# A change to a kernel

A Trainium2 kernel in raw Bass. Each change is traced through the code before it is run; then its result is given, and at the end why.

## The inputs

The reference program's inputs, by name, type and shape:

~~~text
x: float32 [6250, 128]
src: int32 [200000]
dst: int32 [200000]
L0_gnn_w: float32 [256, 128]
L0_gnn_a: float32 [128, 1]
L1_gnn_W: float32 [128, 128]
L1_gnn_A_left: float32 [4, 32, 1]
L1_gnn_A_right: float32 [4, 32, 1]
L1_gnn_residual_projection: float32 [128, 128]
~~~

## The kernel

This version passes the check below. Parts that the changes do not touch are left out, as marked.

~~~python
from contextlib import ExitStack
import concourse.bass as bass
from concourse import mybir
F32 = mybir.dt.float32
BF16 = mybir.dt.bfloat16
I32 = mybir.dt.int32
U32 = mybir.dt.uint32
ALU = mybir.AluOpType
ACT = mybir.ActivationFunctionType
AX = mybir.AxisListType
RMAX = bass.bass_isa.ReduceOp.max
P = 128
# ... lines 13 to 23 left out
W_T = 36
# ... lines 25 to 58 left out
GX = 7
# ... lines 60 to 79 left out
def bin_windows(nc, k, PQ, rows, wide_rows, src_rows, X, x, src, dst, e0):
    NB, RING, E = NBK, 3, dst.shape[0]
    LANE_G, BLK_G, SUB_B, SUB_T, SPREADS = 8, 7, 7, 6, 4
    HALF, LATE = W_T // 2, 8
    EARLY = W_T - LATE
    SAME, FIRST, SECOND = 37 * W_T, FIRST_WINDOWS, 4
    F32R = mybir.dt.float32r
    with Stage(nc) as ctx:
# ... lines 88 to 91 left out
        s = {n: ctx.semaphore("bin_" + n) for n in (
            "keyed", "chain", "spread", "key_spread", "onehot", "same", "base", "base_summed", "picked", "ranked",
            "rank_summed", "rank_spread", "away", "lanes", "late_lanes", "payload", "slots", "raw", "turned", "bytes", "x_turned",
            "x_in_sbuf", "const", "product", "high", "rest", "low")}
# ... lines 96 to 125 left out
        with nc.Block() as block:
# ... lines 127 to 152 left out
            def _(dve):
# ... lines 154 to 200 left out
                def place(n):
# ... lines 202 to 204 left out
                    by = [P, EARLY, P // LANE_G, LANE_G]
                    nc.vector.tensor_tensor(
                        lanes[:, 0:EARLY].rearrange("p t (u v) -> p t u v", v=LANE_G),
                        k.iota_b[:].rearrange("p (u v) -> p u v", v=LANE_G).unsqueeze(1).to_broadcast(by),
                        rank_b[:, 0:EARLY].unsqueeze(2).to_broadcast(by), ALU.is_equal).then_inc(s["lanes"], 1)
# ... lines 210 to 238 left out
            def _(pe):
# ... lines 240 to 296 left out
                def project(n):
                    pe.wait_ge(s["x_in_sbuf"], n + 1)
                    if n >= 2:
                        pe.wait_ge(s["low"], n - 1)
                    nc.tensor.matmul(prod[:, n % 2, 0:2 * C], xt[:, n % 2, :], k.w0, start=True, stop=False, skip_group_check=True
                                     ).then_inc(s["product"], 1)
                def take_off(n):
                    if n == 0:
                        pe.wait_ge(s["const"], 1)
                    pe.wait_ge(s["high"], n + 1)
                    nc.tensor.matmul(prod[:, n % 2, 0:2 * C], negated[:], PQ[:, n, 0, :], start=False, stop=True, skip_group_check=True
# ... lines 308 to 323 left out
            def _(act):
# ... lines 325 to 342 left out
                def measure_ranks(n):
                    if n >= 1:
                        act.wait_ge(s["late_lanes"], n)
                    for t in range(LATE):
                        ins = nc.scalar.activation(far[:, t, :], k.iota_b[:], ACT.Abs, scale=-1.0,
                                                   bias=rank_sum[:, n % 2, EARLY + t:EARLY + t + 1])
                    ins.then_inc(s["away"], 1)
                def place_late(n):
# ... lines 351 to 353 left out
                    nc.scalar.activation(lanes[:, EARLY:W_T], far[:], ACT.Relu, scale=-1.0, bias=k.one_col[:]).then_inc(s["late_lanes"], 1)
                def spread_rank(n):
# ... lines 356 to 358 left out
                    nc.scalar.copy(rank_b[:, 0:EARLY], rank_sum[:, n % 2, 0:EARLY].unsqueeze(2).to_broadcast([P, EARLY, LANE_G])
# ... lines 360 to 379 left out
                def take_high(n):
                    act.wait_ge(s["product"], n + 1)
                    nc.scalar.copy(PQ[:, n, 0, :], prod[:, n % 2, 0:2 * C]).then_inc(s["high"], 1)
                def take_low(n):
                    act.wait_ge(s["rest"], n + 1)
                    nc.scalar.copy(PQ[:, n, 1, :], prod[:, n % 2, 0:2 * C]).then_inc(s["low"], 1)
# ... lines 386 to 410 left out
def score_edges(nc, k, PQ, rows, lane_rows, X, e0, den_out, flag, edges):
    NB, PER = NBK, 13
    R = PAIRS * PER
    HOTS, EARLY, RING = 3, 3, 4
    F32R = mybir.dt.float32r
    def of(r):
        pair, step = divmod(r, PER)
# ... lines 418 to 422 left out
    with Stage(nc) as ctx:
# ... lines 424 to 427 left out
        s = {n: ctx.semaphore("sc_" + n) for n in (
            "const", "chain", "hot", "away", "late_hot", "z", "positive", "leaky", "dotted", "kept", "turned", "exp", "part_high", "part_rest", "part_middle", "parts", "staged", "lane_hot", "added", "opened",
# ... lines 430 to 458 left out
        def late_steps(r):
            pair, step = divmod(r, PER)
# ... lines 461 to 473 left out
        def items_through(group):
            pair, g = divmod(group, 7)
# ... lines 476 to 480 left out
        def slots(pair):
            first = (pair + 1) * PER
            if pair == PAIRS - 2:
                at = dict(keep=3, turn=4, exponent=5, stage=5, high=6, rest=6, middle=7, low=7)
                items = [8 + i // 2 for i in range(DEN)]
            elif pair == PAIRS - 1:
                at = dict(keep=2, turn=2, exponent=2, stage=1, high=2, rest=2, middle=2, low=2)
                items = [2 + i // LANES for i in range(DEN)]
            else:
                at = dict(keep=3, turn=4, exponent=6, stage=7, high=7, rest=8, middle=9, low=10)
# ... lines 491 to 497 left out
        with nc.Block() as block:
# ... lines 499 to 514 left out
            def _(dve):
                ch = Chain(dve, s["chain"])
                def make(r):
# ... lines 518 to 521 left out
                    early = min(w, EARLY)
# ... lines 523 to 544 left out
                def lane_hot(pair, i):
                    group = lane_group(pair, i)
                    o, b0 = den_items(pair)[i]
                    if o == 0 and group >= LANES:
                        dve.wait_ge(s["added"], items_through(group - LANES))
# ... lines 550 to 571 left out
                for r in range(LAST):
# ... lines 573 to 587 left out
                    for pair in due("low", r):
# ... lines 589 to 597 left out
            def _(pe):
                def gather(r):
# ... lines 600 to 604 left out
                    for u in range(0, w, 2):
                        v = min(2, w - u)
                        if u + v > EARLY:
# ... lines 608 to 635 left out
                def add(pair, i):
# ... lines 637 to 641 left out
                    for b in range(GX):
                        at = 3 * (b0 + b)
                        ins = nc.tensor.matmul(nps[:, at:at + 3], ohs[:, lane_group(pair, i) % LANES, b, o, :], ep[:, pair % 2, o, b0 + b, :],
                                               start=False, stop=False, skip_group_check=True)
                    ins.then_inc(s["added"], 1)
                pe.wait_ge(s["const"], 1)
                for r in range(LAST + 1):
# ... lines 649 to 657 left out
                    pair, step = divmod(r - 2, PER)
# ... lines 659 to 666 left out
            def _(act):
                def make(r):
# ... lines 669 to 673 left out
                    nc.scalar.activation(away[:, :, 0:nw, :], bytes_of(r)[:, EARLY, :, 0:nw, :], ACT.Abs,
# ... lines 675 to 678 left out
                    nc.scalar.activation(hot[:, r % HOTS, EARLY, :, 0:nw, :], away[:, :, 0:nw, :], ACT.Relu,
                                         bias=k.one_col[:, 0:1], scale=-1.0).then_inc(s["late_hot"], 1)
                def positive(r):
                    pair, step, b0, w, nw = of(r)
                    act.wait_ge(s["z"], r + 1)
                    if r >= RING:
                        of_pair, of_step = divmod(r - RING, PER)
# ... lines 686 to 706 left out
                def take_high(pair):
                    n0, nw = 2 * pair, (2 if pair < PAIRS - 1 else 1)
                    act.wait_ge(s["exp"], pair + 1)
                    if pair >= 2:
                        act.wait_ge(s["added"], (pair - 1) * DEN)
# ... lines 712 to 729 left out
                for r in range(LAST + 1):
                    if r + 1 < R and of(r + 1)[3] > EARLY:
# ... lines 732 to 742 left out
                    for pair in due("high", r):
# ... lines 744 to 751 left out
def layer0_sums(nc, k, parts, xs, den, src_rows, e0, X, S, mean_var):
    NB, PER = NBK, NBK // GX
    R = NB * PER
    RING, LOADS, KEPT, SPLIT, BANK, WIDENED = 4, 5, 3, 5, 4, 4
    BY_SCALAR = (2, 4, 6)
    F32R = mybir.dt.float32r
    with Stage(nc) as ctx:
# ... lines 759 to 762 left out
        s = {n: ctx.semaphore("l0_" + n) for n in (
            "chain", "scaled", "scaled_late", "part_high", "part_rest", "part_middle", "part_low",
            "hot", "staged", "lane", "lane_wide", "gathered", "messages", "late_messages", "high", "low", "late_wide", "added", "taken", "summed", "stats")}
# ... lines 766 to 769 left out
        lane, lane_wide = sb("lane", [P, KEPT, GX, P], BF16), sb("lane_wide", [P, KEPT, GX, P], F32R)
        lane_pairs = sb("lane_pairs", [P, 2, NB, 2], BF16)
        msg, halves = sb("messages", [P, KEPT, GX, C]), sb("message_halves", [P, KEPT, SPLIT, 2, C], F32R)
        stats, apart = sb("stats", [P, NB, 6]), sb("apart", [P, NB])
        gps = ps("gathered", [P, 2, 1024])
        acc = ps("acc", [P, 2, 512])
# ... lines 776 to 783 left out
        with nc.Block() as block:
            @block.sync
            def _(sp):
                for u in range(R):
                    n, g = divmod(u, PER)
# ... lines 789 to 795 left out
            def _(dve):
# ... lines 797 to 815 left out
                def weigh(t):
                    n, g = divmod(t, PER)
                    dve.wait_ge(s["gathered"], t + 1)
                    if t >= KEPT:
                        dve.wait_ge(s["low"], t - KEPT + 1)
                    nc.vector.tensor_tensor(msg[:, t % KEPT, 0:BANK], gps[:, t % 2, 0:BANK * P].rearrange("p (i c) -> p i c", i=BANK),
                                            e0[:, n, g * GX:g * GX + BANK].unsqueeze(2).to_broadcast([P, BANK, C]), ALU.mult
                                            ).then_inc(s["messages"], 1)
                def take_low(t):
                    dve.wait_ge(s["high"], t + 1)
                    nc.vector.tensor_tensor(halves[:, t % KEPT, :, 1, :], msg[:, t % KEPT, 0:SPLIT], halves[:, t % KEPT, :, 0, :],
                                            ALU.subtract).then_inc(s["low"], 1)
                def take(n):
                    dve.wait_ge(s["added"], (n + 1) * PER)
                    nc.vector.tensor_tensor(X[:, n, :], X[:, n, :], acc[:, n % 2, 0:C], ALU.add).then_inc(s["taken"], 1)
                def take_rest(n):
                    dve.wait_ge(s["taken"], n + 1)
                    nc.vector.tensor_tensor(X[:, n, :], X[:, n, :], acc[:, n % 2, C:2 * C], ALU.add).then_inc(s["summed"], 1)
                def measure(n):
                    dve.wait_ge(s["summed"], n + 1)
# ... lines 836 to 847 left out
                def find_lanes(t):
                    n, g = divmod(t, PER)
                    if t >= KEPT:
                        dve.wait_ge(s["lane_wide"], t - KEPT + 1)
# ... lines 852 to 887 left out
            def _(pool):
                def widen(t):
                    pool.wait_ge(s["lane"], t + 1)
                    if t >= 2:
                        pool.wait_ge(s["low"], t - 1)
                    if t >= KEPT:
                        pool.wait_ge(s["added"], t - KEPT + 1)
                    nc.gpsimd.tensor_copy(lane_wide[:, t % KEPT, 0:WIDENED], lane[:, t % KEPT, 0:WIDENED]).then_inc(s["lane_wide"], 1)
# ... lines 896 to 898 left out
            def _(pe):
                def gather(t):
                    n, g = divmod(t, PER)
# ... lines 902 to 904 left out
                    if t >= 2:
                        pe.wait_ge(s["messages"], t - 1)
# ... lines 907 to 912 left out
                def add_up(t):
                    n, g = divmod(t, PER)
                    pe.wait_ge(s["late_messages"], t + 1)
                    pe.wait_ge(s["lane_wide"], t + 1)
                    pe.wait_ge(s["late_wide"], t + 1)
                    if g == 0 and n >= 2:
                        pe.wait_ge(s["summed"], n - 1)
                    for i in range(SPLIT, GX):
                        nc.tensor.matmul(acc[:, n % 2, 0:C], lane_wide[:, t % KEPT, i, :].bitcast(F32), msg[:, t % KEPT, i, :],
                                         start=(g == 0 and i == SPLIT), stop=False, skip_group_check=True)
                    pe.wait_ge(s["low"], t + 1)
                    for i in range(SPLIT):
                        last = g == PER - 1 and i == SPLIT - 1
                        ins = nc.tensor.matmul(acc[:, n % 2, 0:2 * C], lane_wide[:, t % KEPT, i, :],
                                               halves[:, t % KEPT, i].rearrange("p h c -> p (h c)"), start=False, stop=last,
                                               skip_group_check=True)
                    ins.then_inc(s["added"], 1)
                for t in range(-2, R):
                    if t + 2 < R:
                        gather(t + 2)
                    if t >= 0:
                        add_up(t)
            @block.scalar
            def _(act):
# ... lines 937 to 946 left out
                def weigh_late(t):
                    n, g = divmod(t, PER)
                    act.wait_ge(s["gathered"], t + 1)
                    if t >= KEPT:
                        act.wait_ge(s["added"], t - KEPT + 1)
                    for i in range(BANK, GX):
                        b = g * GX + i
                        ins = nc.scalar.activation(msg[:, t % KEPT, i, :], gps[:, t % 2, i * P:(i + 1) * P], ACT.Copy,
                                                   scale=e0[:, n, b:b + 1])
                    ins.then_inc(s["late_messages"], 1)
                def take_high(t):
                    act.wait_ge(s["messages"], t + 1)
                    act.wait_ge(s["late_messages"], t + 1)
                    nc.scalar.copy(halves[:, t % KEPT, :, 0, :], msg[:, t % KEPT, 0:SPLIT]).then_inc(s["high"], 1)
                def widen_late(t):
                    act.wait_ge(s["lane"], t + 1)
                    if t >= KEPT:
                        act.wait_ge(s["added"], t - KEPT + 1)
                    nc.scalar.copy(lane_wide[:, t % KEPT, WIDENED:GX], lane[:, t % KEPT, WIDENED:GX]).then_inc(s["late_wide"], 1)
# ... lines 966 to 995 left out
def place_of_rows(k, got, S, u):
# ... lines 997 to 1000 left out
    turn, slot = divmod(u - LOADS_1 - AHEAD_1, LOADS_1)
    return got[:, slot], k.rows_loaded[slot], 16 * (turn + 2)
def load_rows(sp, k, got, S, wide_rows, u):
    b, g = divmod(u, NBK // GX)
# ... lines 1005 to 1007 left out
def norm_and_project(nc, k, X, mean_var, hp, R, got, S, wide_rows):
    NB, PER = NBK, 3
    HW, W = C + 2 * HEADS, 2 * C + 2 * HEADS
    G = -(-NB // PER)
    with Stage(nc) as ctx:
# ... lines 1013 to 1016 left out
        s = {n: ctx.semaphore("np_" + n) for n in (
            "chain", "deviation", "normed", "turned", "turned_in_sbuf", "product", "high", "kept", "rest", "middle", "low")}
# ... lines 1019 to 1027 left out
        with nc.Block() as block:
# ... lines 1029 to 1033 left out
            def _(dve):
# ... lines 1035 to 1038 left out
                    ins.then_inc(s["normed"], 1)
                def take_rest(g):
                    dve.wait_ge(s["high"], g + 1)
                    if g >= 2:
                        dve.wait_ge(s["low"], g - 1)
                    nc.vector.tensor_tensor(rest[:, g % 2, 0:count(g), :], product(g), hp[:, blocks(g), 0, :], ALU.subtract
                                            ).then_inc(s["rest"], 1)
                def take_low(g):
                    dve.wait_ge(s["middle"], g + 1)
                    nc.vector.tensor_tensor(hp[:, blocks(g), 2, :], rest[:, g % 2, 0:count(g), :], hp[:, blocks(g), 1, :],
                                            ALU.subtract).then_inc(s["low"], 1)
                ch.link(nc.vector.tensor_scalar(dev[:], mean_var[:, :, 1], LN_EPS, None, ALU.add))
                nc.vector.memset(R[:, NB:, :], 0.0)
                dve.wait_ge(s["deviation"], 1)
                ch.link(nc.vector.reciprocal(rstd[:], dev[:]))
                norm(0)
                norm(1)
                for g in range(G + 1):
                    if g + 2 < G:
                        norm(g + 2)
                    if g < G:
                        take_rest(g)
                    if g >= 1:
                        take_low(g - 1)
            @block.tensor
            def _(pe):
                def turn(g):
                    pe.wait_ge(s["normed"], g + 1)
                    if g >= 2:
                        pe.wait_ge(s["turned_in_sbuf"], g - 1)
                    for i in range(count(g)):
                        ins = nc.tensor.transpose(tps[:, g % 2, i * C:(i + 1) * C], X[:, g * PER + i, :], k.ident[:])
                    ins.then_inc(s["turned"], 1)
                def multiply(g):
                    pe.wait_ge(s["turned_in_sbuf"], g + 1)
                    if g >= 2:
                        pe.wait_ge(s["rest"], g - 1)
                        pe.wait_ge(s["kept"], g - 1)
                    for i in range(count(g)):
                        nc.tensor.matmul(hps[:, g % 2, i * HW:(i + 1) * HW], xt[:, g % 2, i, :], k.w1_all[:, 0:HW], start=True, stop=True)
                        ins = nc.tensor.matmul(rps[:, g % 2, i * C:(i + 1) * C], xt[:, g % 2, i, :], k.w1_all[:, HW:W], start=True,
                                               stop=True)
                    ins.then_inc(s["product"], 1)
                turn(0)
                for g in range(G):
                    if g + 1 < G:
                        turn(g + 1)
                    multiply(g)
            @block.scalar
            def _(act):
                def take_turned(g):
                    act.wait_ge(s["turned"], g + 1)
                    if g >= 2:
                        act.wait_ge(s["product"], g - 1)
                    nc.scalar.copy(xt[:, g % 2, 0:count(g), :], tps[:, g % 2, 0:count(g) * C].rearrange("p (i c) -> p i c", c=C)
                                   ).then_inc(s["turned_in_sbuf"], 1)
                def take_high(g):
                    act.wait_ge(s["product"], g + 1)
                    nc.scalar.copy(hp[:, blocks(g), 0, :], product(g)).then_inc(s["high"], 1)
                def keep(g):
                    nc.scalar.copy(R[:, blocks(g), :], rps[:, g % 2, 0:count(g) * C].rearrange("p (i c) -> p i c", c=C)
                                   ).then_inc(s["kept"], 1)
                def take_middle(g):
                    act.wait_ge(s["rest"], g + 1)
                    nc.scalar.copy(hp[:, blocks(g), 1, :], rest[:, g % 2, 0:count(g), :]).then_inc(s["middle"], 1)
                act.wait_ge(s["chain"], 1)
                nc.scalar.activation(dev[:], dev[:], ACT.Sqrt).then_inc(s["deviation"], 1)
                take_turned(0)
                for g in range(G):
                    if g + 1 < G:
                        take_turned(g + 1)
                    take_high(g)
                    keep(g)
                    take_middle(g)
def layer1(nc, k, hp, got, wide_rows, lane_rows, spare, X, S, den4):
    NB, PER, AHEAD, LOADS = NBK, NBK // GX, 10, 4
# ... lines 1115 to 1121 stand in the diff
        def ps(name, shape, dt=F32):
            return ctx.enter_context(nc.psum_tensor(f"l1_{name}", shape, dt))
        s = {n: ctx.semaphore("l1_" + n) for n in (
            "chain", "const", "hot", "scored", "absent", "first_read", "last_read", "first_lifted", "last_lifted", "top", "all", "negated", "exp", "lane_wide", "late_wide", "gathered",
            "messages", "last_message", "weights", "high", "low", "added", "taken", "summed")}
        hot = sb("onehot", [P, RING + 2, GX, P], BF16)
        src_hot, dst_hot = hot[:, 0:2], hot[:, 2:]
        arrived = [ctx.semaphore(f"l1_lanes_arrived{h}") for h in range(LOADS)]
        absent, never, exp_ready = sb("absent", [P, 2, NB], BF16), sb("never", [P, P], BF16), sb("exp_ready", [P, 1])
        score, weight = sb("score", [P, 2, NB, HEADS]), sb("weight", [P, 2, NB, HEADS])
        parts = spare[:, 2 * GX * CW:2 * GX * CW + NB * HEADS].rearrange("p (i e) -> p i e", e=HEADS)
        top, neg = sb("top", [P, 2]), sb("negated", [P, 2])
        lane, lane_wide = sb("lane", [P, LOADS, GX, P], BF16), sb("lane_wide", [P, WIDE, GX, P], F32R)
        halves, minus_one = sb("message_halves", [P, 2, SPLIT, 2, CW], F32R), sb("minus_one", [P, 1])
        msg = spare[:, 0:2 * GX * CW].rearrange("p (h i c) -> p h i c", h=2, c=CW)
        gps = ps("gathered", [P, 2, 1024])
        sps = ps("scores", [P, 2, 512])
        acc = ps("acc", [P, 2, 512])
        with nc.Block() as block:
            @block.sync
            def _(sp):
                def load_lanes(t):
                    b, g = divmod(t, PER)
                    if t >= LOADS:
                        sp.wait_ge(s["lane_wide"], t - LOADS + 1)
                        sp.wait_ge(s["late_wide"], t - LOADS + 1)
                    sp.dma_start(lane[:, t % LOADS], lane_rows[b, :, GX * g:GX * g + GX, :]).then_inc(arrived[t % LOADS], 16)
                for u in range(LOADS_1 + AHEAD_1, R):
                    turn = (u - LOADS_1 - AHEAD_1) // LOADS_1
                    sp.wait_ge(s["hot"], u - LOADS_1 + 1 if turn else u - LOADS_1 - AHEAD_1 + 1)
                    load_rows(sp, k, got, S, wide_rows, u)
                    if u == LOADS_1 + AHEAD_1:
                        for t in range(LOADS - 1):
                            load_lanes(t)
                    if u >= AHEAD + 2:
                        load_lanes(u - AHEAD - 2 + LOADS - 1)
                for t in range(R - AHEAD - 2 + LOADS - 1, R):
                    load_lanes(t)
            @block.vector
            def _(dve):
                ch = Chain(dve, s["chain"])
                def make(u):
                    rows, arrived, count = place_of_rows(k, got, S, u)
                    dve.wait_ge(arrived, count)
                    if u >= RING:
                        dve.wait_ge(s["gathered"], u - RING + 1)
                    if u >= 2:
                        dve.wait_ge(s["scored"], u - 1)
                    at, to = u % 2, 2 + u % RING
                    nc.vector.tensor_scalar(hot[:, at:to + 1:to - at].rearrange("p a i l -> p a (i l)"), rows,
                                            k.part1[:, 0:1], None, ALU.is_equal).then_inc(s["hot"], 1)
                def take_scores(b, bank, i, j):
                    nc.vector.tensor_reduce(
                        parts[:, i:j, :], sps[:, bank, 0:(j - i) * HP].rearrange("p (i q e) -> p i e q", q=3, e=HEADS),
                        AX.X, ALU.add).then_inc(s["last_read" if bank else "first_read"], 1)
                def lift(b, bank, i, j):
                    dve.wait_ge(s["last_read" if bank else "first_read"], b + 1)
                    if b >= 2:
                        dve.wait_ge(s["exp"], b - 1)
                    flat = parts[:, i:j, :].rearrange("p i e -> p (i e)")
                    nc.vector.scalar_tensor_tensor(out=score[:, b % 2, i:j, :].rearrange("p i e -> p (i e)"), in0=flat, scalar=ALPHA,
                                                   in1=flat, op0=ALU.mult, op1=ALU.max
                                                   ).then_inc(s["last_lifted" if bank else "first_lifted"], 1)
                def take_first(b):
                    dve.wait_ge(s["scored"], b * PER + FIRST // GX)
                    if b >= 1:
                        dve.wait_ge(s["first_lifted"], b)
                    take_scores(b, 0, 0, FIRST)
                def take_last(b):
                    dve.wait_ge(s["scored"], (b + 1) * PER)
                    if b >= 1:
                        dve.wait_ge(s["last_lifted"], b)
                    take_scores(b, 1, FIRST, NB)
                def find_top(b):
                    dve.wait_ge(s["first_lifted"], b + 1)
                    dve.wait_ge(s["last_lifted"], b + 1)
                    if b >= 2:
                        dve.wait_ge(s["all"], b - 1)
                    nc.vector.tensor_reduce(top[:, b % 2:b % 2 + 1], score[:, b % 2].rearrange("p i e -> p (i e)"), AX.X, ALU.max
                                            ).then_inc(s["top"], 1)
                def weigh(t):
                    b, g = divmod(t, PER)
                    dve.wait_ge(s["gathered"], t + 1)
                    if g == 0:
                        dve.wait_ge(s["exp"], b + 1)
                    if t >= 2:
                        dve.wait_ge(s["low"], t - 1)
                    w = GX - 1
                    nc.vector.tensor_tensor(
                        msg[:, t % 2, 0:w, 0:C].rearrange("p i (e d) -> p i e d", e=HEADS),
                        gps[:, t % 2, 0:w * P].rearrange("p (i e d) -> p i e d", i=w, e=HEADS),
                        weight[:, b % 2, g * GX:g * GX + w, :].unsqueeze(3).to_broadcast([P, w, HEADS, D]), ALU.mult
                    ).then_inc(s["messages"], 1)
                def take_low(t):
                    dve.wait_ge(s["high"], t + 1)
                    nc.vector.tensor_tensor(halves[:, t % 2, :, 1, :], msg[:, t % 2, 0:SPLIT, :], halves[:, t % 2, :, 0, :],
                                            ALU.subtract).then_inc(s["low"], 1)
                def add_low(b):
                    dve.wait_ge(s["taken"], b + 1)
                    nc.vector.tensor_tensor(S[:, b, :], S[:, b, :], acc[:, b % 2, CW:CW + C], ALU.add)
                    nc.vector.tensor_tensor(den4[:, b, :], den4[:, b, :], acc[:, b % 2, CW + C:2 * CW], ALU.add).then_inc(s["summed"], 1)
                nc.vector.tensor_scalar(never[:], k.ident_b[:], NEVER, None, ALU.mult).then_inc(s["const"], 1)
                nc.vector.memset(S[:, NB:, :], 0.0)
                nc.vector.memset(den4[:, NB:, :], 1.0)
                nc.vector.memset(minus_one[:], -1.0)
                nc.vector.memset(k.m_all[:], NEVER).then_inc(s["const"], 1)
                for t in range(-AHEAD, R + 1):
                    if t + AHEAD < R:
                        make(t + AHEAD)
                    if (t + 2) % PER == 0 and 0 <= (t + 2) // PER < NB:
                        take_last((t + 2) // PER)
                        lift((t + 2) // PER, 1, FIRST, NB)
                        find_top((t + 2) // PER)
                    if 0 <= t < R:
                        weigh(t)
                    if (t + 4) % PER == 0 and 0 <= (t + 4) // PER < NB:
                        take_first((t + 4) // PER)
                    if t >= 1:
                        take_low(t - 1)
                    if t >= PER and t % PER == 5:
                        add_low(t // PER - 1)
                    if (t + 3) % PER == 0 and 0 <= (t + 3) // PER < NB:
                        lift((t + 3) // PER, 0, 0, FIRST)
                add_low(NB - 1)
            @block.gpsimd
            def _(pool):
                def find_all(b):
                    pool.wait_ge(s["top"], b + 1)
                    nc.gpsimd.partition_all_reduce(k.m_all[:, b:b + 1], top[:, b % 2:b % 2 + 1], P, RMAX).then_inc(s["all"], 1)
                def widen(t):
                    pool.wait_ge(arrived[t % LOADS], 16 * (t // LOADS + 1))
                    if t >= WIDE:
                        pool.wait_ge(s["added"], t - WIDE + 1)
                    pool.wait_ge(s["hot"], min(t + AHEAD, R - 1) + 1)
                    nc.gpsimd.tensor_copy(lane_wide[:, t % WIDE, 0:EARLY], lane[:, t % LOADS, 0:EARLY]).then_inc(s["lane_wide"], 1)
                pool.wait_ge(s["const"], 2)
                find_all(0)
                for t in range(R):
                    b, g = divmod(t, PER)
                    widen(t)
                    if g == PER - 2 and b + 1 < NB:
                        find_all(b + 1)
            @block.tensor
            def _(pe):
                def exclude(b, bank, i, j):
                    nc.tensor.matmul(sps[:, bank, 0:(j - i) * HP].rearrange("p (i c) -> p i c", c=HP)[:, :, 0:HEADS], never[:],
                                     absent[:, b % 2, i:j].unsqueeze(2).to_broadcast([P, j - i, HEADS]), start=True, stop=False,
                                     skip_group_check=True)
                def add_scores(u):
                    b, g = divmod(u, PER)
                    if g == 0:
                        pe.wait_ge(s["absent"], b + 1)
                        if b >= 1:
                            pe.wait_ge(s["first_read"], b)
                        exclude(b, 0, 0, FIRST)
                    if g == FIRST // GX:
                        if b >= 1:
                            pe.wait_ge(s["last_read"], b)
                        exclude(b, 1, FIRST, NB)
                    pe.wait_ge(s["hot"], u + 1)
                    for i in range(GX):
                        n = g * GX + i
                        bank, at = (0, n) if n < FIRST else (1, n - FIRST)
                        o = sps[:, bank, at * HP:(at + 1) * HP]
                        nc.tensor.matmul(o, dst_hot[:, u % RING, i, :], hp[:, n, :, C + HEADS:C + 2 * HEADS], start=False, stop=False,
                                         skip_group_check=True)
                        ins = nc.tensor.matmul(o, src_hot[:, u % 2, i, :], hp[:, b, :, C:C + HEADS], start=False,
                                               stop=(n in (FIRST - 1, NB - 1)), skip_group_check=True)
                    ins.then_inc(s["scored"], 1)
                def gather(t):
                    b, g = divmod(t, PER)
                    if t >= 2:
                        pe.wait_ge(s["messages"], t - 1)
                        pe.wait_ge(s["last_message"], t - 1)
                    for i in range(GX):
                        for q in range(3):
                            ins = nc.tensor.matmul(gps[:, t % 2, i * P:(i + 1) * P], dst_hot[:, t % RING, i, :],
                                                   hp[:, g * GX + i, q, 0:C], start=(q == 0), stop=(q == 2))
                    ins.then_inc(s["gathered"], 1)
                def add_up(t):
                    b, g = divmod(t, PER)
                    pe.wait_ge(s["messages"], t + 1)
                    pe.wait_ge(s["weights"], t + 1)
                    pe.wait_ge(s["lane_wide"], t + 1)
                    if g == 0 and b >= 2:
                        pe.wait_ge(s["summed"], b - 1)
                    for i in range(SPLIT, GX):
                        if i == GX - 1:
                            pe.wait_ge(s["last_message"], t + 1)
                            pe.wait_ge(s["late_wide"], t + 1)
                        nc.tensor.matmul(acc[:, b % 2, 0:CW], lane_wide[:, t % WIDE, i, :].bitcast(F32), msg[:, t % 2, i, :],
                                         start=(g == 0 and i == SPLIT), stop=False, skip_group_check=True)
                    pe.wait_ge(s["low"], t + 1)
                    for i in range(SPLIT):
                        last = g == PER - 1 and i == SPLIT - 1
                        ins = nc.tensor.matmul(acc[:, b % 2, 0:2 * CW], lane_wide[:, t % WIDE, i, :],
                                               halves[:, t % 2, i].rearrange("p h c -> p (h c)"), start=False, stop=last,
                                               skip_group_check=True)
                    ins.then_inc(s["added"], 1)
                pe.wait_ge(s["const"], 1)
                for t in range(-AHEAD, R):
                    if t + AHEAD < R:
                        add_scores(t + AHEAD)
                    if 0 <= t + 2 < R:
                        gather(t + 2)
                    if t >= 0:
                        add_up(t)
            @block.scalar
            def _(act):
                def find_absent(b):
                    if b >= 2:
                        act.wait_ge(s["scored"], (b - 1) * PER)
                    nc.scalar.activation(absent[:, b % 2], k.SL[:, 0, 0:NB, b], ACT.Relu, scale=-1.0).then_inc(s["absent"], 1)
                def exponent(b):
                    act.wait_ge(s["all"], b + 1)
                    if b >= 2:
                        act.wait_ge(s["exp"], b - 1)
                    nc.scalar.activation(neg[:, b % 2:b % 2 + 1], k.m_all[:, b:b + 1], ACT.Copy, scale=-1.0).then_inc(s["negated"], 1)
                    act.wait_ge(s["negated"], b + 1)
                    if b >= 2:
                        act.wait_ge(s["messages"], (b - 1) * PER)
                        act.wait_ge(s["last_message"], (b - 1) * PER)
                        act.wait_ge(s["weights"], (b - 1) * PER)
                    nc.scalar.activation(weight[:, b % 2], score[:, b % 2], ACT.Exp, bias=neg[:, b % 2:b % 2 + 1]
                                         ).then_inc(s["exp"], 1)
                def copy_weights(t):
                    b, g = divmod(t, PER)
                    if g == 0:
                        act.wait_ge(s["exp"], b + 1)
                    if t >= 2:
                        act.wait_ge(s["added"], t - 1)
                        act.wait_ge(s["low"], t - 1)
                    nc.scalar.copy(msg[:, t % 2, :, C:CW], weight[:, b % 2, g * GX:(g + 1) * GX, :]).then_inc(s["weights"], 1)
                def take_high(t):
                    act.wait_ge(s["messages"], t + 1)
                    act.wait_ge(s["weights"], t + 1)
                    if t >= 2:
                        act.wait_ge(s["added"], t - 1)
                    nc.scalar.copy(halves[:, t % 2, :, 0, :], msg[:, t % 2, 0:SPLIT, :]).then_inc(s["high"], 1)
                def weigh_last(t):
                    b, g = divmod(t, PER)
                    i, n = GX - 1, g * GX + GX - 1
                    for e in range(HEADS):
                        ins = nc.scalar.activation(msg[:, t % 2, i, e * D:(e + 1) * D], gps[:, t % 2, i * P + e * D:i * P + (e + 1) * D],
                                                   ACT.Copy, scale=weight[:, b % 2, n, e:e + 1])
                    ins.then_inc(s["last_message"], 1)
                def widen_late(t):
                    act.wait_ge(arrived[t % LOADS], 16 * (t // LOADS + 1))
                    if t >= WIDE:
                        act.wait_ge(s["added"], t - WIDE + 1)
                    nc.scalar.copy(lane_wide[:, t % WIDE, EARLY:GX], lane[:, t % LOADS, EARLY:GX]).then_inc(s["late_wide"], 1)
                def take(b):
                    act.wait_ge(s["added"], (b + 1) * PER)
                    nc.scalar.copy(S[:, b, :], acc[:, b % 2, 0:C])
                    nc.scalar.copy(den4[:, b, :], acc[:, b % 2, C:CW]).then_inc(s["taken"], 1)
                def lower(b):
                    nc.scalar.activation(X[:, b, :], X[:, b, :], ACT.Identity, bias=minus_one[:])
                act.wait_ge(s["const"], 2)
                nc.scalar.activation(exp_ready[:], k.one_col[:], ACT.Exp)
                find_absent(0)
                find_absent(1)
                for t in range(-4, R + 4):
                    if (t + 1) % PER == 0 and 0 <= (t + 1) // PER < NB:
                        exponent((t + 1) // PER)
                    if 0 <= t < R:
                        copy_weights(t)
                        take_high(t)
                        weigh_last(t)
                    if 0 <= t + 1 < R:
                        widen_late(t + 1)
                    if t >= 0 and (t - 2) % PER == 0 and (t - 2) // PER + 2 < NB:
                        find_absent((t - 2) // PER + 2)
                    if (t - 3) % PER == 0 and 1 <= (t - 3) // PER:
                        take((t - 3) // PER - 1)
                    if 0 <= t < R and t % PER == 1:
                        lower(t // PER)
G = 8
COPIES = 4
class General:
    def __init__(self, nc, k, ctx, tag, src, dst):
        self.tag = tag
        self.T = src.shape[0] // EP
        self.ITERS = self.T // (2 * G)
        assert self.ITERS * 2 * G == self.T
        self.NP = k.NI * P
        def sb(name, shape, dt=F32):
            return ctx.enter_context(nc.sbuf_tensor(f"{tag}_{name}", shape, dt))
# ... lines 1409 to 1425 left out
    def prepare(self, nc, k, ctx, src, dst):
# ... lines 1427 to 1432 left out
        with nc.Block() as block:
# ... lines 1434 to 1439 left out
            def _(act):
                act.wait_ge(ready, 1)
                for acc in self.accs:
                    act.dma_start(self.blocks(acc), zero[:]).then_inc(zs, 16)
# ... lines 1444 to 1455 left out
def general_project(nc, k, g, name, X, weights, stores):
    width = weights.shape[1]
    tag = f"{g.tag}_{name}"
    with Stage(nc) as ctx:
# ... lines 1460 to 1465 left out
        PER = 16 * len(stores)
        with nc.Block() as block:
# ... lines 1468 to 1475 left out
            def _(pe):
# ... lines 1477 to 1479 left out
                with pe.Fori(0, k.NI // 2) as it:
                    for h in range(2):
# ... lines 1482 to 1486 left out
                        nc.tensor.matmul(g.bank_b[:, h, 0:width], xt[:, h, :], weights, start=True, stop=True
# ... lines 1488 to 1510 left out
        PER = 16 * 2 * G
# ... lines 1512 to 1545 left out
def general_denominators(nc, k, g, weight, heads, prepare_weights, den):
    HI, K = k.NI, 4
    L, W = g.T // (2 * K), heads * HI
    with Stage(nc) as ctx:
# ... lines 1550 to 1556 left out
        ready, chain, opened, closed, zeros = (sem(n) for n in ("weights", "chain", "opened", "closed", "zeros"))
        hot, taken = ([sem(f"{n}{h}") for h in range(2)] for n in ("onehot", "taken"))
        with nc.Block() as block:
# ... lines 1560 to 1563 left out
            def _(dve):
# ... lines 1565 to 1573 left out
                with dve.Fori(0, L) as it:
                    ch.enter(it)
                    for h in range(2):
                        t0 = it * (2 * K) + h * K
                        dve.wait_ge(taken[h], it + 1)
# ... lines 1579 to 1595 left out
            def _(pe):
                pe.wait_ge(zeros, 1)
                nc.tensor.matmul(g.bank_c[:, 0:W], k.ones[:], zero[:], start=True, stop=False).then_inc(opened, 1)
                for h in range(2):
                    pe.sem_inc(taken[h], 1)
                with pe.Fori(0, L) as it:
                    for h in range(2):
# ... lines 1603 to 1606 left out
                        ins.then_inc(taken[h], 1)
                nc.tensor.matmul(g.bank_c[:, 0:W], k.ones[:], zero[:], start=False, stop=True).then_inc(closed, 1)
def general_sums(nc, k, g, table, pick, key, weigh, S, R):
    with Stage(nc) as ctx:
# ... lines 1611 to 1617 left out
        idx_ready, gathered, msg_ready, diag_ready, rows_ready, same_ready, summed, out_ready = (pair(n) for n in (
            "indices", "gathered", "messages", "diagonals", "key_rows", "targets", "tile_sums", "sums_in_sbuf"))
        scattered = [sem(f"scattered{c}") for c in range(COPIES)]
        chain = sem("chain")
        PER, STEPS = 16 * G, 7
# ... lines 1623 to 1625 left out
        with nc.Block() as block:
            @block.scalar
            def _(act):
                for h in range(2):
                    act.sem_inc(out_ready[h], 1)
                with act.Fori(0, g.ITERS) as it:
# ... lines 1632 to 1635 left out
                    for h in range(2):
                        act.wait_ge(summed[h], it + 2)
# ... lines 1638 to 1669 left out
            def _(dve):
# ... lines 1671 to 1674 left out
                with dve.Fori(0, g.ITERS) as it:
                    ch.enter(it)
                    for h in range(2):
# ... lines 1678 to 1685 left out
                        dve.wait_ge(summed[1 - h], it + h + 1)
# ... lines 1687 to 1703 left out
            def _(pe):
                for h in range(2):
                    pe.sem_inc(summed[h], 1)
                with pe.Fori(0, g.ITERS) as it:
                    for h in range(2):
# ... lines 1709 to 1721 left out
                        ins.then_inc(summed[h], 1)
        first, others, added = sem("first_loaded"), sem("others_loaded"), sem("added")
        with nc.Block() as block:
            @block.sync
            def _(sp):
                sp.dma_start(S[:], g.blocks(g.accs[0])).then_inc(first, 16)
                for c in range(1, COPIES):
                    if c > 1:
                        sp.wait_ge(added, c - 1)
# ... lines 1731 to 1733 left out
            def _(dve):
                dve.wait_ge(first, 16)
                for c in range(1, COPIES):
                    dve.wait_ge(others, 16 * c)
                    nc.vector.tensor_tensor(S[:], S[:], R[:], ALU.add).then_inc(added, 1)
                    dve.wait_ge(added, c)
# ... lines 1740 to 1827 left out
def load_and_place(nc, k, sb, X, x, src, dst, w0, a0, w1, a_left, a_right, w_res):
# ... lines 1829 to 1839 left out
    with Stage(nc) as ctx:
        psum = ctx.enter_context(nc.psum_tensor("const_psum", [P, 512], F32))
        wpsum = ctx.enter_context(nc.psum_tensor("win_psum", [P, 512], F32))
        s = {n: ctx.semaphore("const_" + n) for n in (
            "dst_loaded", "weights_loaded", "zeroed", "offsets", "iota", "chain", "counted", "summed", "w_ready", "w_turned", "w_turned_in_sbuf",
            "w_attention")}
        with nc.Block() as block:
# ... lines 1847 to 1870 left out
            def _(dve):
# ... lines 1872 to 1900 left out
                dve.wait_ge(s["summed"], 1)
# ... lines 1902 to 1914 left out
            def _(pe):
                pe.wait_ge(s["counted"], 1)
                nc.tensor.matmul(wpsum[:, 0:NW], k.ones[0:SAMPLED, :], count[0:SAMPLED, :], start=True, stop=True).then_inc(s["summed"], 1)
# ... lines 1918 to 1972 left out
def elu_and_norm(nc, k, X, S, R, den4, eps, out):
    NB, PER, BANKS, N = NBK, 4, 8, out.shape[0]
# ... lines 1975 to 1977 left out
    with Stage(nc) as ctx:
        def sb(name, shape, dt=F32):
            return ctx.enter_context(nc.sbuf_tensor(f"fin_{name}", shape, dt))
        s = {n: ctx.semaphore("fin_" + n) for n in (
            "chain", "gap", "decay", "divided", "summed", "negative", "positive", "exponent", "elu", "added", "added_late", "stats", "variance",
# ... lines 1983 to 2002 left out
        with nc.Block() as block:
# ... lines 2004 to 2014 left out
            def _(dve):
# ... lines 2016 to 2020 left out
                def add_residual(g):
                    dve.wait_ge(s["divided"], g + 1)
                    nc.vector.tensor_tensor(flat(S, g), flat(S, g), flat(R, g), ALU.add).then_inc(s["summed"], 1)
# ... lines 2024 to 2030 left out
                def measure(g):
                    if g < BANKS:
                        dve.wait_ge(s["added"], g + 1)
# ... lines 2034 to 2101 left out
            def _(pe):
                def begin(g):
                    nc.tensor.matmul(total[:, g, 0:count(g) * C], k.ident[:], flat(X, g), start=True, stop=False)
                def add_up(g):
                    pe.wait_ge(s["positive"], g + 1)
                    nc.tensor.matmul(total[:, g, 0:count(g) * C], k.ident[:], flat(S, g), start=False, stop=False)
                    pe.wait_ge(s["exponent"], g + 1)
                    nc.tensor.matmul(total[:, g, 0:count(g) * C], k.ident[:], flat(R, g), start=False, stop=True
                                     ).then_inc(s["added"], 1)
                for g in range(BANKS):
                    begin(g)
                for g in range(BANKS):
                    add_up(g)
            @block.scalar
            def _(act):
                def negative(g):
                    act.wait_ge(s["summed"], g + 1)
# ... lines 2119 to 2151 left out
def gnn_program(nc, x, src, dst, w0, a0, w1, a_left, a_right, w_res, out):
# ... lines 2153 to 2157 left out
    with Stage(nc) as ctx:
# ... lines 2159 to 2181 left out
        e0 = sb("e0", [P, k.NI, k.NI])
# ... lines 2183 to 2193 left out
        with ExitStack() as scope:
# ... lines 2195 to 2197 left out
            PQ = scope.enter_context(nc.sbuf_tensor("pq", [P, NBK, 2, 2 * C], mybir.dt.float32r))
# ... lines 2199 to 2206 left out
        S, R, den4 = sb("S", [P, k.NI, C]), sb("R", [P, k.NI, C]), sb("den4", [P, k.NI, HEADS])
# ... lines 2208 to 2243 left out
~~~

## The check

Each version is built for the chip and then run in the instruction-level simulator with its race detector on. The run must end, and the outputs must be finite and agree with the reference within bounds. A version can fail by a data race, a semaphore race, a deadlock, NaN or inf, wrong values, a read of memory that it has not written, or a refusal by the build. The simulator fills memory that was never written with NaN and refuses most reads of bytes that still belong to an earlier tile.

## Change 1, to the kernel above

~~~diff
--- before.py
+++ after.py
@@ -1115,7 +1115,7 @@
     R = NB * PER
     RING = AHEAD + 1
     CW, HP, FIRST = C + HEADS, 3 * HEADS, 28
-    SPLIT, EARLY, WIDE, F32R = 6, 6, 3, mybir.dt.float32r
+    SPLIT, EARLY, WIDE, F32R = 5, 6, 3, mybir.dt.float32r
     with Stage(nc) as ctx:
         def sb(name, shape, dt=F32):
             return ctx.enter_context(nc.sbuf_tensor(f"l1_{name}", shape, dt))
~~~

### Trace

1. The diff has one hunk. In `layer1`, `SPLIT` goes from 6 to 5, while `EARLY` = 6, `WIDE` = 3 and `GX` = 7 stay. It touches `halves` (`[P, 2, SPLIT, 2, CW]`), the `0:SPLIT` slices of `msg` in `take_high` and `take_low`, both loops of `add_up`, and the `start` and `last` conditions for `acc`.

2. Shapes. `halves` shrinks from six to five blocks per slot. `take_high` writes `halves[:, t % 2, :, 0, :]` from `msg[:, t % 2, 0:5, :]`, and `take_low` uses the same five blocks. `msg` lives in `spare[:, 0:2 * GX * CW]`, which does not depend on `SPLIT`. Nothing grows, and the shapes agree.

3. Sum coverage. The first loop now takes i = 5, 6 in fp32 and the second takes i = 0..4 in halves. All seven blocks are added once. The new matmul reads `lane_wide[..., 5, :].bitcast(F32)` and the fp32 `msg[..., 5, :]`, the same kinds of operand as i = 6, so both sides are fp32 out of SBUF into PSUM.

4. Accumulation. `start=(g == 0 and i == SPLIT)` now falls on i = 5, which is still the first matmul of the group. The Trainium skill's PSUM page says that such a matmul clears the written bits of its whole bank, so the columns `CW:2*CW` are overwritten by the first halves matmul, at i = 0. The wait `s["summed"], b - 1` stands before the loop and covers `acc[:, b % 2]`. `last` falls on i = 4, the end of the second loop. The flags hold.

5. Are the inputs of i = 5 ready? `lane_wide[..., 0:EARLY]` covers 0..5 and is posted by Pool as `lane_wide`, which PE awaits at t + 1. `weigh` writes blocks 0..5 (`w = GX - 1`), posted as `messages`. `copy_weights` writes columns `C:CW` of all blocks, posted as `weights`. All three are awaited before the loop. Block 6 keeps its two waits under `i == GX - 1`. The reads after writes are ordered.

6. Is the reuse of `msg[:, t % 2, 5]` ordered after the new PE read? Before, blocks 0..5 were read only by `take_high` and `take_low`, so `dve.wait_ge(s["low"], t - 1)` in `weigh(t)` was enough. Now `add_up(t - 2)` on PE reads block 5 directly. Take t = 2. `weigh(2)` writes `msg[:, 0, 0:6, 0:C]`. Its waits are `gathered` >= 3 and `low` >= 1.

7. `low` >= 1 means `take_low(0)`, which waits `high` >= 1, which follows `messages` and `weights` of t = 0. None of these waits for `added`. `gathered` >= 3 means `gather(2)`. The PE loop at t = 0 runs `add_scores(10)`, `gather(2)`, `add_up(0)` in that order, so `gather(2)` is issued before the reading matmul and orders nothing after it.

8. Could an earlier DVE wait close it? In the same trip `make(12)` waits `gathered` >= 2 and `scored` >= 11. The latter is `add_scores(10)`, again ahead of `add_up(0)` in PE order. `take_low(1)` comes after `weigh(2)` in its trip. ACT's `copy_weights(2)` does wait `added` >= 1, but it does not guard DVE's write of block 5, and `weigh(2)` awaits nothing that ACT posts after it.

9. Middle trip, t = 20. `weigh(20)` needs `gathered` >= 21 (`gather(20)`, PE trip 18, before `add_up(18)`), `low` >= 19 (through `high` 19, where `take_high(18)` waits only `added` >= 17) and, from `make(30)`, `scored` >= 29 (`add_scores(28)`, PE trip 18 too). None reaches the i = 5 matmul of `add_up(18)`. That matmul can still be held at `lane_wide` >= 19 by Pool while DVE overwrites block 5. The last trip, t = R - 1, has the same `low` and `gathered` waits against `add_up(R - 3)`.

10. At g == 0 there is also `exp` >= b + 1. ACT's `exponent(b)` runs in its trip b*PER - 1, after `copy_weights(b*PER - 2)`, which waits `added` >= b*PER - 3. That covers only up to `add_up(b*PER - 4)`, two short of the needed one, and other trips lack this wait anyway.

11. Remaining places. `halves` is overwritten by `take_high(t)` after `added` >= t - 1, and `lane_wide` by both wideners after `added` >= t - 2; these hold. No wait was added and no increment changed, so no new cycle arises.

12. The deciding fault is an unordered pair on `msg[:, t % 2, 5, 0:C]`: the PE read in `add_up(t - 2)` against the DVE write in `weigh(t)`. It is missing an order from t = 2 onward, whatever the timing. Wrong values would follow only if the write actually wins. The forecast is a data race.

Verdict before the run: it fails with a data race (chance of passing: 4 in 100).

### Result

The version failed with a data race.

~~~text
RaceCondition: Single-core race (core 0)
WRITE(e0) without proper synchronization with prior op READ(e0) which is PE instruction #22563, but this WRITE is only synchronized with PE instructions through #22562.
Prior Instruction I-56604 :  PE Matmult wait:S[l1_lane_wide]>=1 out=[dt.float32@l1_acc_set:[[1024, 128], [1, 132]]] in=[dt.float32@e0_set+660:[[2500, 128], [1, 132]], dt.float32@l1_lane_wide_set+640:[[2688, 128], [1, 128]]] start_tensor_calc=True stop_tensor_calc=False tile_size=(128, 128) tile_position=(0, 0) 
Current Instruction I-50907 : DVE TensorTensor wait:S[l1_low]>=1 out=[dt.float32@e0_set:[[2500, 128], [132, 6], [1, 128]]] in=[dt.float32@l1_gathered_set:[[2048, 128], [1, 768]], dt.float32@l1_weight_set+56:[[392, 128], [1, 24], [0, 32]]] op=AluOpType.mult  update:S[l1_messages]++1
~~~

## Trying a fix

Step 6 found it. The READ at `e0_set+660` is block 5 (5 * 132) in `add_up(0)`, PE #22563; the WRITE, waiting `l1_low` >= 1, is `weigh(2)` over six blocks. PE #22562 falls one short. `weigh` must await `added`, keeping `SPLIT` = 5.

~~~diff
--- before.py
+++ after.py
@@ -1207,4 +1207,5 @@
                     if t >= 2:
                         dve.wait_ge(s["low"], t - 1)
+                        dve.wait_ge(s["added"], t - 1)
                     w = GX - 1
                     nc.vector.tensor_tensor(
~~~

`added` >= t - 1 is posted after the last matmul of `add_up(t - 2)`, so its block 5 read precedes `weigh(t)`. The new risk is a cycle: `add_up(t - 2)` needs `low` >= t - 1, from `take_low(t - 2)` in DVE trip t - 1, and `add_scores(t + 8)` needs `make(t + 8)` from trip t - 2. Both precede the wait. Block 6 and columns `C:CW` already await `added`. A hidden second fault seems unlikely. Chance of passing: 93 in 100.

The patched version passed the check.

The pass confirms that `added` >= t - 1 orders the overwrite; the patched version was not run on a chip. It cures the fault and keeps `SPLIT` = 5. "`weigh` must await `added`" is too strong: a new semaphore, incremented by the i = 5 matmul and awaited in `weigh`, would serve. The chosen count also covers the halves matmuls of `add_up(t - 2)`, which gives up their overlap with `weigh(t)`, and it makes the retained `low` wait redundant.

## Why change 1 failed

A write to a reused block has to be ordered after every engine's last read of it. With `SPLIT` = 6, blocks 0 to 5 of `msg` reached PE only through `halves`, so `low`, posted after the ACT and DVE reads, covered all their readers. On a chip the hazard is real: the Trainium skill's architecture page says that engines run in parallel and synchronize only through semaphores.

The trace in hindsight. Steps 6 and 7 decided the case, and they hold: PE gained a direct read of block 5, and neither `low` nor `gathered` orders the overwrite after it. The failing run stopped at the first pair, so it did not test the middle trip of step 9; the patched version ran through every trip.

To carry over. When a change gives a buffer block a new reader, such as a direct matmul read in place of a copy, check that the block's next overwrite is ordered after that reader, by its own wait or through a chain of others. A semaphore incremented by an earlier instruction on the reader's queue does not by itself give that order.
